# A change to a kernel

A Trainium2 kernel in raw Bass. Each change is traced through the code before it is run; then its result is given, and at the end why.

## The inputs

From the reference program:

~~~python
kernel_name = 'mk_xattn_ffn_d2_seqx_r8_c143a3'
~~~

The reference program's inputs, by name, type and shape:

~~~text
x: float32 [2, 256, 128]
ctx_1024: float32 [2, 512, 128]
mask_BxS2_bf1: bool [2, 512]
L0_xattn_Wq: float32 [128, 128]
L0_xattn_Wk: float32 [128, 128]
L0_xattn_Wv: float32 [128, 128]
L0_xattn_Wo: float32 [128, 128]
L0_xattn_bo: float32 [128]
L0_ffn_W_router: float32 [128, 8]
L0_ffn_b_router: float32 [8]
L0_ffn_W1: float32 [8, 128, 512]
L0_ffn_b1: float32 [8, 512]
L0_ffn_W2: float32 [8, 512, 128]
L0_ffn_b2: float32 [8, 128]
L1_xattn_cos: float32 [512, 32]
L1_xattn_sin: float32 [512, 32]
L1_xattn_ln_lat_g: float32 [128]
L1_xattn_ln_lat_b: float32 [128]
L1_xattn_ln_ctx_g: float32 [128]
L1_xattn_ln_ctx_b: float32 [128]
L1_xattn_Wq: float32 [128, 1024]
L1_xattn_Wkv: float32 [128, 2048]
L1_xattn_Wo: float32 [1024, 128]
L1_xattn_bo: float32 [128]
L1_ffn_weight: float32 [128, 128]
L1_ffn_bias: float32 [128]
~~~

## The kernel

This version passes the check below. Parts that the changes do not touch are left out, as marked.

~~~python
import math
from contextlib import ExitStack
import numpy as np
import concourse.bass as bass
from concourse import mybir
P = 128
B, S, S2, D = 2, 256, 512, 128
T, C = B * S, B * S2
TT, CT = T // P, C // P
QT, KT = S // P, S2 // P
H = 16
DK0 = D // H
DK1 = 64
HALF = DK1 // 2
PAIRS = H // 2
G = H // 4
E, FF, FT = 8, 4 * D, 4
NPART = 3
ROWS = NPART * NPART * DK0
MASK_ROW = ROWS
MAX_ROW = 96
NEG = 1.0e10
EPS = 1e-5
CLIP = 11.0
RING = 8
RING1 = 6
EARLY = 4
UNITS = B * H
ONE_ONE = float(np.uint32(0x3F803F80).view(np.float32))
MAGIC = 1.5 * 2.0 ** 23
def build(nc, a, out):
    f32, f32r, bf16, u8 = mybir.dt.float32, mybir.dt.float32r, mybir.dt.bfloat16, mybir.dt.uint8
    ALU, ACT, AX = mybir.AluOpType, mybir.ActivationFunctionType, mybir.AxisListType
    ctx = ExitStack()
    with ctx:
        def sb(name, shape, dt=f32):
            return ctx.enter_context(nc.sbuf_tensor(name, shape, dt))
        def over(name, shape, dt, offset):
            return nc.alloc_sbuf_tensor_at(name, shape, dt, offset=offset)
        def next_at():
            return (nc.sbuf_base + 31) // 32 * 32
        def sem(name):
            return ctx.enter_context(nc.semaphore(name))
        k_scr = nc.dram_tensor("k_scr", (B, NPART, P, S2), bf16, kind="Internal").ap()
        q_scr = nc.dram_tensor("q_scr", (B, NPART, P, S), bf16, kind="Internal").ap()
        m_scr = nc.dram_tensor("m_scr", (NPART, C), bf16, kind="Internal").ap()
        reg_k_at = next_at()
        reg_k = sb("reg_k", [P, 8192])
        Ks = reg_k[:, :].bitcast(bf16).rearrange("p (b h t) -> p b h t", b=B, h=H)
        kst0 = over("kst0", [P, H, S2], f32r, reg_k_at)
        reg_q = sb("reg_q", [P, 4096])
        Qs = reg_q[:, :].bitcast(bf16).rearrange("p (b h t) -> p b h t", b=B, h=H)
        rk1 = reg_q[:, :].rearrange("p (g h t) -> p g h t", g=G, h=2)
        wo1 = reg_q[:, 0:PAIRS * D].rearrange("p (a d) -> p a d", a=PAIRS)
        reg_p = sb("reg_p", [P, RING * 1024])
        prob = reg_p[:, :].rearrange("p (r n) -> p r n", r=RING)
        rot = reg_p[:, :].rearrange("p (r h w n) -> p r h w n", r=G, h=2, w=2)
        kround = reg_p[:, 6144:8192].rearrange("p (r n) -> p r n", r=4)
# ... lines 59 to 73 left out
        oT1 = reg_z[:, :].rearrange("p (b a t) -> p b a t", b=B, a=PAIRS)
        w1_at = next_at()
        w1 = sb("w1", [P, E, FF])
        w2_at = next_at()
        w2 = sb("w2", [P, E, FT, D])
        wv1 = reg_p[:, 7168:8192]
        kst1 = [over(f"kst1_{i}", [P, H // 2, S2], f32r, at) for i, at in enumerate((w1_at, w2_at))]
        v1 = sb("v1", [P, CT, H * DK1])
        v0 = sb("v0", [P, CT, H, DK0 + 1])
        ctx_tok = sb("ctx_tok", [P, CT, D])
        wq1 = ctx_tok[:, :, :].rearrange("p c d -> p (c d)")
        ctxT = sb("ctxT", [P, C])
        x = sb("x", [P, TT, D])
        xb = sb("xb", [P, TT, D])
        y = sb("y", [P, TT, D])
        yT = sb("yT", [P, T])
        l0w = sb("l0w", [P, 4, D])
        wk1_at = next_at()
        wk1 = sb("wk1", [P, 2 * G, P])
        sums = ctxT[:, :].rearrange("p (r q) -> p r q", r=4)
        half_sums = v0[:, :, :, :].rearrange("p c h d -> p (c h d)")[:, 0:2 * S].rearrange("p (k q) -> p k q", k=2)
        reg_r_at = next_at()
        reg_r = sb("reg_r", [P, 2 * S2])
        cosT, sinT = reg_r[:, 0:S2], reg_r[:, S2:2 * S2]
        qq = [over(f"qq{i}", [P, 2, 2 * S], f32r, at) for i, at in enumerate((wk1_at, reg_r_at))]
# ... lines 99 to 111 left out
        ones = sb("ones", [P, P])
# ... lines 113 to 125 left out
        rs1 = sb("rs1", [P, 2, S])
# ... lines 127 to 138 left out
        st2 = [ctx.enter_context(nc.psum_tensor(f"st{i}", [P, 1024], f32)) for i in range(2)]
        b4, b5, b6, b7 = (ctx.enter_context(nc.psum_tensor(f"b{i}", [P, 512], f32)) for i in (4, 5, 6, 7))
        bank = [st2[0][:, 0:512], st2[0][:, 512:1024], st2[1][:, 0:512], st2[1][:, 512:1024],
                b4[:, :], b5[:, :], b6[:, :], b7[:, :]]
# ... lines 143 to 163 left out
        misc_ps, misc_done = sem("misc_ps"), sem("misc_done")
        mt_parts = sem("mt_parts")
        max_rows = [sem(f"max_rows{q}") for q in range(2 * B)]
        st_ps, st_exp = sem("st_ps"), sem("st_exp")
        clipped, summed = sem("clipped"), sem("summed")
# ... lines 169 to 171 left out
        h_ps, h_sb, y_ps, y_acc = sem("h_ps"), sem("h_sb"), sem("y_ps"), sem("y_acc")
        rot_m, rkey_sb = sem("rot_m"), sem("rkey_sb")
        kh_sb, kl_sb = sem("kh_sb"), sem("kl_sb")
        kst_out = [[sem(f"kst{b}_out{i}") for i in range(2)] for b in range(B)]
        xbias, x_new = sem("xbias"), sem("x_new")
        q1_ps, qh_sb, ql_sb = sem("q1_ps"), sem("qh_sb"), sem("ql_sb")
        pv1, o1_sb = sem("pv1"), sem("o1_sb")
# ... lines 179 to 182 left out
        order = []
        maxima = [("mx", q, i) for q in range(2 * B) for i in range(H)]
        def next_maxima(n):
            for _ in range(min(n, len(maxima))):
                order.append(maxima.pop(0))
                if order[-1][2] == 1 and order[-1][1]:
                    order.append(("mt", order[-1][1] - 1))
            if order[-1][0] == "st" and ("mt", 2 * B - 1) not in order:
                order.append(("mt", 2 * B - 1))
# ... lines 192 to 211 left out
        kp_at = {1: 0, 2: 1, 4: 2, 6: 3, 9: 4, 10: 5, 11: 6, 12: 7}
        for n in range(B * E):
# ... lines 214 to 220 left out
            if kp_at.get(n - 1, G) < G:
                order.append(("ks", kp_at[n - 1]))
# ... lines 223 to 228 left out
            if n >= B * E - 2:
                order.append(("q1", n - B * E + 2))
        for n in range(UNITS // 2):
            for e in range(2):
                order.append(("s1", 2 * n + e))
                if n == 0 and e == 0:
                    order.append(("ln1", 1, 0))
            if n + 2 < UNITS // 2:
                order.append(("q1", n + 2))
            if n < 2:
                order.append(("ln1", 1, n + 1))
            if n:
                order.append(("o1", n - 1))
            if n < G:
                order.append(("ks", G + n))
            if n == 2:
                order.append(("l1t", 1))
            if n == PAIRS + 2:
                order.append(("w1o", 0))
        order += [("w1p", 0, 3), ("o1", UNITS // 2 - 1), ("w1p", 3, PAIRS - 1), ("w1o", 1)]
        misc = {}
        norm = {}
        for item in order:
# ... lines 252 to 255 left out
        def key_parts(i):
            if i < G:
                return rot[:, i, :, 1, :], rot[:, i, :, 0, :]
            i -= G
            return kround[:, 2 * (i % 2):2 * (i % 2) + 2, :], rk1[:, i // 2 * 2:i // 2 * 2 + 2, i % 2, :]
        def stacked(b, h):
            return kst0[:, h, :] if b == 0 else kst1[h // (H // 2)][:, h % (H // 2), :]
        def stacked_half(b, g, j, part, half):
            r = part * DK1 + half * HALF
            if b == 0:
                return kst0[r:r + HALF, 4 * g + j:4 * g + j + 5:4, :].bitcast(f32)
            return kst1[g // 2][r:r + HALF, j:j + 5:4, :].bitcast(f32)
        @block.sync
        def _(sp):
            def load(dst, src, s):
                sp.dma_start(dst, src).then_inc(s, 16)
# ... lines 272 to 287 left out
                def stack_keys(i):
                    r = i * NPART * DK0
                    sp.dma_start(Ks[r:r + NPART * DK0, b, :, :],
                                 k_scr[b].rearrange("j (d h) t -> (j d) h t", h=H)).then_inc(stack[b], 16)
                def stack_queries(i):
                    r = i * NPART * DK0
                    sp.dma_start(Qs[r:r + NPART * DK0, b, :, :].rearrange("p h t -> p (h t)"),
                                 q_scr[b, i].rearrange("(d h) t -> d (h t)", h=H)[None, :, :]
                                 .broadcast_to([NPART, DK0, H * S])).then_inc(stack[b], 16)
# ... lines 297 to 333 left out
            sp.dma_start(wq1, a["wq1"]).then_inc(in_wq, 16)
            sp.wait_ge(st_ps, UNITS)
            for i in range(G // 2):
                sp.wait_ge(kl_sb, 2 * i + 2)
                for half in range(2):
                    for part in range(2):
                        for j in range(4):
                            sp.dma_start(stacked_half(0, 2 * i, j, part, half),
                                         rot[HALF * j:HALF * (j + 1), 2 * i:2 * i + 2, half, 1 - part, :]
                                         ).then_inc(kst_out[0][i], 16)
            sp.wait_ge(h_ps, B * E * FT)
            sp.wait_ge(y_ps, B * E)
            for i in range(G):
                sp.wait_ge(kl_sb, G + i + 1)
                for part in range(2):
                    for j in range(4):
                        sp.dma_start(stacked_half(1, i // 2 * 2, j, part, i % 2),
                                     key_parts(G + i)[part][HALF * j:HALF * (j + 1), :, :]).then_inc(kst_out[1][i % 2], 16)
# ... lines 352 to 358 left out
        def _(pool):
            steps = [0]
            def link(ins):
                steps[0] += 1
                ins.then_inc(pool_step, 1)
                pool.wait_ge(pool_step, steps[0])
# ... lines 365 to 376 left out
            def power(tiles, first=CT):
                powers[0] += 1
                pool.wait_ge(stats, powers[0])
                nc.gpsimd.tensor_tensor(rstd[:, first:first + tiles], ve[:, first:first + tiles],
                                        mhalf[:, :].broadcast_to([P, tiles]), ALU.pow).then_inc(pow_done, 1)
# ... lines 382 to 402 left out
            for item in order:
# ... lines 404 to 421 left out
                elif kind == "kp":
                    n = item[1]
                    pool.wait_ge(rot_m, n + 1)
                    for half, op in ((0, ALU.subtract), (1, ALU.add)):
                        src = rot[:, n % G, half, :, :]
                        dst = src[:, 0, :] if n < G else rk1[:, n - G, half, :]
                        nc.gpsimd.tensor_tensor(dst, src[:, 0, :], src[:, 1, :], op).then_inc(rkey_sb, 1)
                elif kind == "s1":
                    u = item[1]
                    pool.wait_ge(clipped, u + 1)
                    if u:
                        pool.wait_ge(summed, u)
                    p4 = prob[:, u % RING1, :].rearrange("p (k q) -> p k q", k=KT)
                    link(nc.gpsimd.tensor_tensor(half_sums, p4[:, 0:2, :], p4[:, 2:4, :], ALU.add))
                    if u >= 4:
                        pool.wait_ge(pv1, (u - 4) // 2 + 1)
                    nc.gpsimd.tensor_tensor(sums[:, u % 4, :], half_sums[:, 0, :], half_sums[:, 1, :],
                                            ALU.add).then_inc(summed, 1)
# ... lines 440 to 446 left out
        def _(act):
            def load(dst, src, s):
                act.dma_start(dst, src).then_inc(s, 16)
            load(lncol[:, :], a["lncol"], in_cols)
            def values(n):
                act.wait_ge(v1_ps, n + 1)
                nc.scalar.activation(v1[:, n // 2, 512 * (n % 2):512 * (n % 2) + 512], bank[n % 4],
                                     ACT.Copy).then_inc(v1_sb, 1)
# ... lines 455 to 473 left out
            for item in order:
# ... lines 475 to 502 left out
                elif kind == "l1t":
                    b = item[1]
                    act.wait_ge(misc_ps, misc[item])
                    nc.scalar.activation(yT[:, b * S:(b + 1) * S], bank[7][:, 0:S], ACT.Identity,
                                         scale=lncol[:, 0:1], bias=lncol[:, 1:2]).then_inc(misc_done, 1)
                elif kind == "ks":
                    i = item[1]
                    act.wait_ge(rkey_sb, 2 * i + 2 if i < G else 2 * B * G)
                    if i >= G + 2:
                        act.wait_ge(kst_out[1][i % 2], 16 * 8)
                    rounded, rest = key_parts(i)
                    nc.scalar.activation(rounded.bitcast(f32r), rest, ACT.Copy).then_inc(kh_sb, 1)
                elif kind == "q1":
                    n = item[1]
                    act.wait_ge(q1_ps, n + 1)
                    if n >= 2:
                        act.wait_ge(st_ps, UNITS + 2 * n - 2)
                    nc.scalar.activation(qq[n % 2][:, 0, :], bank[6], ACT.Copy).then_inc(qh_sb, 1)
                elif kind == "s1":
                    u = item[1]
                    act.wait_ge(st_ps, UNITS + u + 1)
                    if u >= RING1:
                        act.wait_ge(pv1, (u - RING1) // 2 + 1)
                        act.wait_ge(summed, u - RING1 + 1)
                    elif u == 0:
                        act.wait_ge(rkey_sb, 2 * B * G)
                    nc.scalar.activation(prob[:, u % RING1, :], st2[u % 2][:, :], ACT.Exp,
                                         scale=DK1 ** -0.5).then_inc(st_exp, 1)
        @block.vector
        def _(dve):
            steps = [0]
            def link(ins):
                steps[0] += 1
                ins.then_inc(dve_step, 1)
                dve.wait_ge(dve_step, steps[0])
            norms = [0]
            def norm_stats(src, first, tiles, at=CT):
                for t in range(tiles):
                    last = nc.vector.bn_stats(st[:, at + t, :], src[:, first + t, :])
                link(last)
                for t in range(tiles):
                    last = nc.vector.bn_aggr(mv[:, at + t, :], st[:, at + t, :])
                link(last)
                nc.vector.tensor_scalar_add(ve[:, at:at + tiles], mv[:, at:at + tiles, 1], EPS).then_inc(stats, 1)
                norms[0] += 1
            def norm_apply(dst, src, first, tiles):
                dve.wait_ge(pow_done, norms[0])
                for t in range(tiles):
                    last = nc.vector.tensor_scalar(dst[:, first + t, :], src[:, first + t, :], mv[:, CT + t, 0:1],
                                                   rstd[:, CT + t:CT + t + 1], ALU.subtract, ALU.mult)
                last.then_inc(normed, 1)
            def layer_norm(dst, src, first, tiles):
                norm_stats(src, first, tiles)
                norm_apply(dst, src, first, tiles)
            def split(dst, src, tmp):
                link(nc.vector.tensor_copy(dst[0], src))
                link(nc.vector.tensor_tensor(tmp, src, dst[0], ALU.subtract))
                link(nc.vector.tensor_copy(dst[1], tmp))
                return nc.vector.tensor_tensor(dst[2], tmp, dst[1], ALU.subtract)
            def take(item):
                dve.wait_ge(misc_ps, misc[item])
# ... lines 564 to 589 left out
            for item in order:
# ... lines 591 to 617 left out
                elif kind in ("wo", "w1o"):
# ... lines 619 to 623 left out
                    if item == ("w1o", 1):
                        for t in range(QT):
                            last = nc.vector.tensor_tensor(x[:, b * QT + t, :], bank[7 - t][:, 0:D], xb[:, b * QT + t, :],
# ... lines 627 to 694 left out
                elif kind == "kp":
# ... lines 696 to 698 left out
                    if n >= G:
                        dve.wait_ge(kst_out[0][(n - G) // 2], 16 * 16)
# ... lines 701 to 704 left out
                    nc.vector.tensor_tensor(r[:, 0, 0, :], bank[6], cosT, ALU.mult)
                    nc.vector.tensor_tensor(r[:, 1, 1, :], bank[6], sinT, ALU.mult).then_inc(rot_m, 1)
                elif kind == "ks":
                    i = item[1]
                    dve.wait_ge(kh_sb, i + 1)
                    rounded, rest = key_parts(i)
                    nc.vector.tensor_tensor(rest, rest, rounded, ALU.subtract).then_inc(kl_sb, 1)
                elif kind == "q1":
                    n = item[1]
                    dve.wait_ge(qh_sb, n + 1)
                    nc.vector.tensor_tensor(qq[n % 2][:, 1, :], bank[6], qq[n % 2][:, 0, :].bitcast(f32),
                                            ALU.subtract).then_inc(ql_sb, 1)
# ... lines 717 to 724 left out
                elif kind == "s1":
                    u = item[1]
                    dve.wait_ge(st_exp, UNITS + u + 1)
                    nc.vector.tensor_scalar(prob[:, u % RING1, :], prob[:, u % RING1, :], math.exp(-CLIP),
                                            math.exp(CLIP), ALU.max, ALU.min).then_inc(clipped, 1)
                elif kind == "o1":
                    n = item[1]
                    dve.wait_ge(pv1, n + 1)
                    link(nc.vector.reciprocal(rs1[:, n % 2, :], bank[4 + n % 2][:, S:2 * S]))
                    nc.vector.tensor_tensor(oT1[:, n // PAIRS, n % PAIRS, :],
                                            bank[4 + n % 2][:, 0:S], rs1[:, n % 2, :], ALU.mult).then_inc(o1_sb, 1)
                    if n == 3:
                        nc.vector.tensor_reduce(sc[:, 1:2], wf[:, :], AX.X, ALU.add,
                                                apply_absolute_value=True).then_inc(sc_sb, 1)
                    elif n == UNITS // 2 - 1:
# ... lines 740 to 758 left out
        def _(pe):
            def mm(o, l, r, start=True, stop=True):
                return nc.tensor.matmul(o, l, r, start=start, stop=stop)
            def transposes(src, first, tiles, dst):
                for t in range(tiles):
                    last = nc.tensor.transpose(dst[:, t * P:(t + 1) * P], src[:, first + t, :], ident[:, :])
                return last
            def values(n):
                if n >= 4:
                    pe.wait_ge(v1_sb, n - 3)
                mm(bank[n % 4], ctxT[:, (n // 2) * P:(n // 2 + 1) * P],
                   wv1[:, 512 * (n % 2):512 * (n % 2) + 512]).then_inc(v1_ps, 1)
            def free(item):
                if misc[item] > 1:
                    pe.wait_ge(misc_done, misc[item] - 1)
# ... lines 774 to 796 left out
            for item in order:
# ... lines 798 to 800 left out
                if kind == "v1":
# ... lines 802 to 861 left out
                elif kind in ("yt", "l1t"):
                    b = item[1]
                    pe.wait_ge(normed, norm[("wo", b) if kind == "yt" else ("ln1", b, 2)])
                    transposes(y, b * QT, QT, bank[7]).then_inc(misc_ps, 1)
                elif kind == "rt":
# ... lines 867 to 919 left out
                elif kind == "q1":
                    n = item[1]
                    b, p = n // PAIRS, n % PAIRS
                    if p == 0:
                        pe.wait_ge(misc_done, misc[("l1t", b)])
                        pe.wait_ge(in_wq, 16)
                    if n:
                        pe.wait_ge(ql_sb, n)
                    else:
                        pe.wait_ge(rot_m, B * G)
                    for e in range(2):
                        for twice in range(2):
                            w = (2 * p + e) * DK1
                            last = mm(bank[6][twice * DK1:(twice + 1) * DK1, e * S:(e + 1) * S], wq1[:, w:w + DK1],
                                      yT[:, b * S:(b + 1) * S])
                    last.then_inc(q1_ps, 1)
                elif kind == "s1":
                    u = item[1]
                    b, h = u // H, u % H
                    if u % 2 == 0:
                        pe.wait_ge(ql_sb, u // 2 + 1)
                    if u == 0:
                        pe.wait_ge(h_sb, B * E * FT)
                    if h == 0:
                        for i in range(2):
                            pe.wait_ge(kst_out[b][i], 16 * 16)
                    if u >= 2:
                        pe.wait_ge(st_exp, UNITS + u - 1)
                    for k in range(KT):
                        for part in range(2):
                            last = mm(st2[u % 2][:, k * S:(k + 1) * S], stacked(b, h)[:, k * P:(k + 1) * P],
                                      qq[u // 2 % 2][:, part, (h % 2) * S:(h % 2 + 1) * S], start=(part == 0), stop=(part == 1))
                    last.then_inc(st_ps, 1)
                elif kind == "o1":
                    n = item[1]
                    b, p = n // PAIRS, n % PAIRS
                    pe.wait_ge(clipped, 2 * n + 2)
                    if n >= 2:
                        pe.wait_ge(o1_sb, n - 1)
                    elif n == 0:
                        pe.wait_ge(y_acc, B * E)
                    dst = bank[4 + n % 2]
                    for k in range(KT):
                        for e in range(2):
                            h = 2 * p + e
                            mm(dst[64 * e:64 * e + 64, 0:S], v1[:, b * KT + k, h * DK1:(h + 1) * DK1],
                               prob[:, (2 * n + e) % RING1, k * S:(k + 1) * S], start=(k == 0), stop=(k == KT - 1))
                    pe.wait_ge(summed, 2 * n + 2)
                    for e in range(2):
                        last = mm(dst[64 * e:64 * e + 64, S:2 * S], ones[:, 0:64], sums[:, (2 * n + e) % 4, :])
                    last.then_inc(pv1, 1)
                elif kind == "w1p":
                    pe.wait_ge(misc_done, misc[("w1o", 1)] - 1)
                    pe.wait_ge(ql_sb, UNITS // 2)
                    pe.wait_ge(o1_sb, PAIRS + item[2])
                    for t in range(QT):
                        for p in range(item[1], item[2]):
                            mm(bank[7 - t][:, 0:D], oT1[:, 1, p, t * P:(t + 1) * P], wo1[:, p, :],
                               start=(p == 0), stop=False)
                elif kind == "w1o":
                    b = item[1]
                    if b == 0:
                        pe.wait_ge(in_wo, 16)
                        pe.wait_ge(sc_sb, 1)
                        mm(bank[7][:, S:S + 1], ones[:, :], sc[:, 1:2])
                    pe.wait_ge(o1_sb, PAIRS * (b + 1))
                    for t in range(QT):
                        if b == 1:
                            p = PAIRS - 1
                            last = mm(bank[7 - t][:, 0:D], oT1[:, b, p, t * P:(t + 1) * P], wo1[:, p, :], start=False)
# ... lines 990 to 1007 left out
def kernel(**inputs):
# ... lines 1009 to 1012 left out
    wkv = v["L1_xattn_Wkv"]
    wk = wkv[:, :H * DK1].reshape(D, G, 4, 2, 32).transpose(0, 1, 3, 2, 4).reshape(D, H * DK1)
    arrays = {
# ... lines 1016 to 1028 left out
        "wq1": v["L1_xattn_Wq"], "wk1": wk, "wv1": wkv[:, H * DK1:], "wo1": v["L1_xattn_Wo"],
# ... lines 1030 to 1033 left out
    aps = {n: nc.dram_tensor("in_" + n, a.shape, mybir.dt.from_np(a.dtype), kind="ExternalInput").ap()
           for n, a in arrays.items()}
    out = nc.dram_tensor("out_0", (TT, P, D), mybir.dt.float32, kind="ExternalOutput").ap()
# ... lines 1037 to 1040 left out
~~~

## The check

Each version is built for the chip and then run in the instruction-level simulator with its race detector on. The run must end, and the outputs must be finite and agree with the reference within bounds. A version can fail by a data race, a semaphore race, a deadlock, NaN or inf, wrong values, a read of memory that it has not written, or a refusal by the build. The simulator fills memory that was never written with NaN and refuses most reads of bytes that still belong to an earlier tile.

## Change 1, to the kernel above

~~~diff
--- before.py
+++ after.py
@@ -23,31 +23,27 @@
 EPS = 1e-5
 CLIP = 11.0
 RING = 8
-RING1 = 6
+RING1 = 8
+GROUPS = B * G
 EARLY = 4
 UNITS = B * H
 ONE_ONE = float(np.uint32(0x3F803F80).view(np.float32))
 MAGIC = 1.5 * 2.0 ** 23
 def build(nc, a, out):
-    f32, f32r, bf16, u8 = mybir.dt.float32, mybir.dt.float32r, mybir.dt.bfloat16, mybir.dt.uint8
+    f32, bf16, u8 = mybir.dt.float32, mybir.dt.bfloat16, mybir.dt.uint8
     ALU, ACT, AX = mybir.AluOpType, mybir.ActivationFunctionType, mybir.AxisListType
     ctx = ExitStack()
     with ctx:
         def sb(name, shape, dt=f32):
             return ctx.enter_context(nc.sbuf_tensor(name, shape, dt))
-        def over(name, shape, dt, offset):
-            return nc.alloc_sbuf_tensor_at(name, shape, dt, offset=offset)
-        def next_at():
-            return (nc.sbuf_base + 31) // 32 * 32
         def sem(name):
             return ctx.enter_context(nc.semaphore(name))
         k_scr = nc.dram_tensor("k_scr", (B, NPART, P, S2), bf16, kind="Internal").ap()
         q_scr = nc.dram_tensor("q_scr", (B, NPART, P, S), bf16, kind="Internal").ap()
         m_scr = nc.dram_tensor("m_scr", (NPART, C), bf16, kind="Internal").ap()
-        reg_k_at = next_at()
         reg_k = sb("reg_k", [P, 8192])
         Ks = reg_k[:, :].bitcast(bf16).rearrange("p (b h t) -> p b h t", b=B, h=H)
-        kst0 = over("kst0", [P, H, S2], f32r, reg_k_at)
+        kst = reg_k[:, :].rearrange("p (b a t) -> p b a t", b=B, a=PAIRS)
         reg_q = sb("reg_q", [P, 4096])
         Qs = reg_q[:, :].bitcast(bf16).rearrange("p (b h t) -> p b h t", b=B, h=H)
         rk1 = reg_q[:, :].rearrange("p (g h t) -> p g h t", g=G, h=2)
@@ -55,7 +51,6 @@
         reg_p = sb("reg_p", [P, RING * 1024])
         prob = reg_p[:, :].rearrange("p (r n) -> p r n", r=RING)
         rot = reg_p[:, :].rearrange("p (r h w n) -> p r h w n", r=G, h=2, w=2)
-        kround = reg_p[:, 6144:8192].rearrange("p (r n) -> p r n", r=4)
         qz = reg_p[:, 0:512].rearrange("p (t d) -> p t d", t=TT)
         qzb = reg_p[:, 512:768].bitcast(bf16).rearrange("p (t d) -> p t d", t=TT)
         qzT = reg_p[:, 768:1024].bitcast(bf16)
@@ -72,12 +67,10 @@
         o0 = reg_z[:, 0:2048].rearrange("p (g q) -> p g q", g=B * G)
         hT = reg_z[:, 2048:4096].rearrange("p (r f t) -> p r f t", r=2, f=FT)
         oT1 = reg_z[:, :].rearrange("p (b a t) -> p b a t", b=B, a=PAIRS)
-        w1_at = next_at()
         w1 = sb("w1", [P, E, FF])
-        w2_at = next_at()
+        hsum = w1[:, :, :]
         w2 = sb("w2", [P, E, FT, D])
         wv1 = reg_p[:, 7168:8192]
-        kst1 = [over(f"kst1_{i}", [P, H // 2, S2], f32r, at) for i, at in enumerate((w1_at, w2_at))]
         v1 = sb("v1", [P, CT, H * DK1])
         v0 = sb("v0", [P, CT, H, DK0 + 1])
         ctx_tok = sb("ctx_tok", [P, CT, D])
@@ -88,14 +81,10 @@
         y = sb("y", [P, TT, D])
         yT = sb("yT", [P, T])
         l0w = sb("l0w", [P, 4, D])
-        wk1_at = next_at()
         wk1 = sb("wk1", [P, 2 * G, P])
-        sums = ctxT[:, :].rearrange("p (r q) -> p r q", r=4)
-        half_sums = v0[:, :, :, :].rearrange("p c h d -> p (c h d)")[:, 0:2 * S].rearrange("p (k q) -> p k q", k=2)
-        reg_r_at = next_at()
         reg_r = sb("reg_r", [P, 2 * S2])
         cosT, sinT = reg_r[:, 0:S2], reg_r[:, S2:2 * S2]
-        qq = [over(f"qq{i}", [P, 2, 2 * S], f32r, at) for i, at in enumerate((wk1_at, reg_r_at))]
+        qp = reg_r[:, :].rearrange("p (r a q) -> p r a q", r=2, a=2)
         maskb = sb("maskb", [P, C], u8)
         mask16 = sb("mask16", [16, C // 16], u8)
         mval = sb("mval", [16, 2, C // 16])
@@ -171,11 +160,10 @@
         rt_lg, rt_ex, rt_w = sem("rt_lg"), sem("rt_ex"), sem("rt_w")
         h_ps, h_sb, y_ps, y_acc = sem("h_ps"), sem("h_sb"), sem("y_ps"), sem("y_acc")
         rot_m, rkey_sb = sem("rot_m"), sem("rkey_sb")
-        kh_sb, kl_sb = sem("kh_sb"), sem("kl_sb")
         kst_out = [[sem(f"kst{b}_out{i}") for i in range(2)] for b in range(B)]
         xbias, x_new = sem("xbias"), sem("x_new")
-        q1_ps, qh_sb, ql_sb = sem("q1_ps"), sem("qh_sb"), sem("ql_sb")
-        pv1, o1_sb = sem("pv1"), sem("o1_sb")
+        q1_ps, q1_sb = sem("q1_ps"), sem("q1_sb")
+        pv1, s1_ps, rs_sb, o1_sb = sem("pv1"), sem("s1_ps"), sem("rs_sb"), sem("o1_sb")
         sc_ps, sc_sb = sem("sc_ps"), sem("sc_sb")
         qz_sb, qz_ps, qzT_sb, f_ps, fin = (sem(n) for n in ("qz_sb", "qz_ps", "qzT_sb", "f_ps", "fin"))
         stored = sem("stored")
@@ -218,34 +206,35 @@
             if n in kp_at:
                 order.append(("kp", kp_at[n]))
             order.append(("yy", n))
-            if kp_at.get(n - 1, G) < G:
-                order.append(("ks", kp_at[n - 1]))
             if n < E:
                 order.append(left.pop(0))
             if E - 1 <= n < E + 2:
                 order.append(("ln1", 0, n - E + 1))
             if n == E + 2:
                 order.append(("l1t", 0))
-            if n >= B * E - 2:
-                order.append(("q1", n - B * E + 2))
-        for n in range(UNITS // 2):
-            for e in range(2):
-                order.append(("s1", 2 * n + e))
-                if n == 0 and e == 0:
-                    order.append(("ln1", 1, 0))
-            if n + 2 < UNITS // 2:
-                order.append(("q1", n + 2))
-            if n < 2:
-                order.append(("ln1", 1, n + 1))
-            if n:
-                order.append(("o1", n - 1))
-            if n < G:
-                order.append(("ks", G + n))
-            if n == 2:
+            if n == B * E - 1:
+                order.append(("q1", 0))
+        for g in range(GROUPS):
+            order.append(("s1", 2 * g))
+            if g == 0:
+                order.append(("ln1", 1, 0))
+            if g + 1 < GROUPS:
+                order.append(("q1", g + 1))
+            if g:
+                order.append(("o1", g - 1, 0))
+            else:
+                order.append(("ln1", 1, 1))
+            order.append(("s1", 2 * g + 1))
+            if g:
+                order += [("o1", g - 1, 1), ("os", g - 1), ("nrm", g - 1)]
+            else:
+                order.append(("ln1", 1, 2))
+            if g == 1:
                 order.append(("l1t", 1))
-            if n == PAIRS + 2:
+            if g == G + 1:
                 order.append(("w1o", 0))
-        order += [("w1p", 0, 3), ("o1", UNITS // 2 - 1), ("w1p", 3, PAIRS - 1), ("w1o", 1)]
+        last = GROUPS - 1
+        order += [("os", last), ("w1p", 0, 4), ("o1", last, 0), ("w1p", 4, 6), ("o1", last, 1), ("nrm", last), ("w1o", 1)]
         misc = {}
         norm = {}
         for item in order:
@@ -253,18 +242,10 @@
                 misc[item] = len(misc) + 1
             if item[0] in ("wo", "w1o") or item[0] == "ln1" and item[2]:
                 norm[item] = 2 + len(norm)
-        def key_parts(i):
-            if i < G:
-                return rot[:, i, :, 1, :], rot[:, i, :, 0, :]
-            i -= G
-            return kround[:, 2 * (i % 2):2 * (i % 2) + 2, :], rk1[:, i // 2 * 2:i // 2 * 2 + 2, i % 2, :]
-        def stacked(b, h):
-            return kst0[:, h, :] if b == 0 else kst1[h // (H // 2)][:, h % (H // 2), :]
-        def stacked_half(b, g, j, part, half):
-            r = part * DK1 + half * HALF
-            if b == 0:
-                return kst0[r:r + HALF, 4 * g + j:4 * g + j + 5:4, :].bitcast(f32)
-            return kst1[g // 2][r:r + HALF, j:j + 5:4, :].bitcast(f32)
+        def rotated(n):
+            return rot[:, n, :, 0, :] if n < G else rk1[:, n - G, :, :]
+        def shipped(i, half):
+            return rot[:, 2 * i:2 * i + 2, half, 0, :] if i < G // 2 else rk1[:, 2 * i - G:2 * i - G + 2, half, :]
         @block.sync
         def _(sp):
             def load(dst, src, s):
@@ -333,22 +314,14 @@
             sp.wait_ge(tr, 3)
             sp.dma_start(wq1, a["wq1"]).then_inc(in_wq, 16)
             sp.wait_ge(st_ps, UNITS)
-            for i in range(G // 2):
-                sp.wait_ge(kl_sb, 2 * i + 2)
+            for i in range(G):
+                b, a0 = i // (G // 2), 4 * (i % (G // 2))
+                sp.wait_ge(rkey_sb, 2 * (2 * i + 2))
                 for half in range(2):
-                    for part in range(2):
-                        for j in range(4):
-                            sp.dma_start(stacked_half(0, 2 * i, j, part, half),
-                                         rot[HALF * j:HALF * (j + 1), 2 * i:2 * i + 2, half, 1 - part, :]
-                                         ).then_inc(kst_out[0][i], 16)
-            sp.wait_ge(h_ps, B * E * FT)
-            sp.wait_ge(y_ps, B * E)
-            for i in range(G):
-                sp.wait_ge(kl_sb, G + i + 1)
-                for part in range(2):
                     for j in range(4):
-                        sp.dma_start(stacked_half(1, i // 2 * 2, j, part, i % 2),
-                                     key_parts(G + i)[part][HALF * j:HALF * (j + 1), :, :]).then_inc(kst_out[1][i % 2], 16)
+                        r = j % 2 * DK1 + half * HALF
+                        sp.dma_start(kst[r:r + HALF, b, a0 + j // 2:a0 + j // 2 + 3:2, :],
+                                     shipped(i, half)[HALF * j:HALF * (j + 1), :, :]).then_inc(kst_out[b][i % 2], 16)
             for i in range(2):
                 sp.wait_ge(kst_out[1][i], 16 * 8)
             sp.dma_start(wo1, a["wo1"].rearrange("(a p) d -> p a d", p=P)).then_inc(in_wo, 16)
@@ -424,19 +397,7 @@
                     pool.wait_ge(rot_m, n + 1)
                     for half, op in ((0, ALU.subtract), (1, ALU.add)):
                         src = rot[:, n % G, half, :, :]
-                        dst = src[:, 0, :] if n < G else rk1[:, n - G, half, :]
-                        nc.gpsimd.tensor_tensor(dst, src[:, 0, :], src[:, 1, :], op).then_inc(rkey_sb, 1)
-                elif kind == "s1":
-                    u = item[1]
-                    pool.wait_ge(clipped, u + 1)
-                    if u:
-                        pool.wait_ge(summed, u)
-                    p4 = prob[:, u % RING1, :].rearrange("p (k q) -> p k q", k=KT)
-                    link(nc.gpsimd.tensor_tensor(half_sums, p4[:, 0:2, :], p4[:, 2:4, :], ALU.add))
-                    if u >= 4:
-                        pool.wait_ge(pv1, (u - 4) // 2 + 1)
-                    nc.gpsimd.tensor_tensor(sums[:, u % 4, :], half_sums[:, 0, :], half_sums[:, 1, :],
-                                            ALU.add).then_inc(summed, 1)
+                        nc.gpsimd.tensor_tensor(rotated(n)[:, half, :], src[:, 0, :], src[:, 1, :], op).then_inc(rkey_sb, 1)
                 elif kind == "w1o":
                     b = item[1]
                     power(QT)
@@ -505,29 +466,24 @@
                     act.wait_ge(misc_ps, misc[item])
                     nc.scalar.activation(yT[:, b * S:(b + 1) * S], bank[7][:, 0:S], ACT.Identity,
                                          scale=lncol[:, 0:1], bias=lncol[:, 1:2]).then_inc(misc_done, 1)
-                elif kind == "ks":
-                    i = item[1]
-                    act.wait_ge(rkey_sb, 2 * i + 2 if i < G else 2 * B * G)
-                    if i >= G + 2:
-                        act.wait_ge(kst_out[1][i % 2], 16 * 8)
-                    rounded, rest = key_parts(i)
-                    nc.scalar.activation(rounded.bitcast(f32r), rest, ACT.Copy).then_inc(kh_sb, 1)
                 elif kind == "q1":
+                    g = item[1]
+                    act.wait_ge(q1_ps, g + 1)
+                    if g >= 2:
+                        act.wait_ge(st_ps, UNITS + 4 * (g - 1))
+                    nc.scalar.activation(qp[:, g % 2, :, :], bank[6].rearrange("p (a q) -> p a q", a=2),
+                                         ACT.Copy).then_inc(q1_sb, 1)
+                elif kind == "s1":
                     n = item[1]
-                    act.wait_ge(q1_ps, n + 1)
-                    if n >= 2:
-                        act.wait_ge(st_ps, UNITS + 2 * n - 2)
-                    nc.scalar.activation(qq[n % 2][:, 0, :], bank[6], ACT.Copy).then_inc(qh_sb, 1)
-                elif kind == "s1":
-                    u = item[1]
-                    act.wait_ge(st_ps, UNITS + u + 1)
-                    if u >= RING1:
-                        act.wait_ge(pv1, (u - RING1) // 2 + 1)
-                        act.wait_ge(summed, u - RING1 + 1)
-                    elif u == 0:
+                    if n == 0:
                         act.wait_ge(rkey_sb, 2 * B * G)
-                    nc.scalar.activation(prob[:, u % RING1, :], st2[u % 2][:, :], ACT.Exp,
-                                         scale=DK1 ** -0.5).then_inc(st_exp, 1)
+                    for u in (2 * n, 2 * n + 1):
+                        act.wait_ge(st_ps, UNITS + u + 1)
+                        if u >= RING1:
+                            act.wait_ge(pv1, (u - RING1) // 4 + 1)
+                            act.wait_ge(summed, u - RING1 + 1)
+                        nc.scalar.activation(prob[:, u % RING1, :], st2[u % 2][:, :], ACT.Exp,
+                                             scale=DK1 ** -0.5).then_inc(st_exp, 1)
         @block.vector
         def _(dve):
             steps = [0]
@@ -623,7 +579,7 @@
                         nc.vector.tensor_scalar_mul(sc[:, 2:3], bank[7][:, S:S + 1], 1.0 / (D * D))
                     if item == ("w1o", 1):
                         for t in range(QT):
-                            last = nc.vector.tensor_tensor(x[:, b * QT + t, :], bank[7 - t][:, 0:D], xb[:, b * QT + t, :],
+                            last = nc.vector.tensor_tensor(x[:, b * QT + t, :], bank[2 * t][:, 0:D], xb[:, b * QT + t, :],
                                                            ALU.add)
                         last.then_inc(misc_done, 1)
                     else:
@@ -704,16 +660,6 @@
                     nc.vector.tensor_tensor(r[:, 1, 0, :], bank[7], cosT, ALU.mult).then_inc(misc_done, 1)
                     nc.vector.tensor_tensor(r[:, 0, 0, :], bank[6], cosT, ALU.mult)
                     nc.vector.tensor_tensor(r[:, 1, 1, :], bank[6], sinT, ALU.mult).then_inc(rot_m, 1)
-                elif kind == "ks":
-                    i = item[1]
-                    dve.wait_ge(kh_sb, i + 1)
-                    rounded, rest = key_parts(i)
-                    nc.vector.tensor_tensor(rest, rest, rounded, ALU.subtract).then_inc(kl_sb, 1)
-                elif kind == "q1":
-                    n = item[1]
-                    dve.wait_ge(qh_sb, n + 1)
-                    nc.vector.tensor_tensor(qq[n % 2][:, 1, :], bank[6], qq[n % 2][:, 0, :].bitcast(f32),
-                                            ALU.subtract).then_inc(ql_sb, 1)
                 elif kind == "ln1":
                     _, b, i = item
                     if i:
@@ -723,20 +669,31 @@
                     if i < 2:
                         norm_stats(y if i else x, b * QT, QT)
                 elif kind == "s1":
-                    u = item[1]
-                    dve.wait_ge(st_exp, UNITS + u + 1)
-                    nc.vector.tensor_scalar(prob[:, u % RING1, :], prob[:, u % RING1, :], math.exp(-CLIP),
-                                            math.exp(CLIP), ALU.max, ALU.min).then_inc(clipped, 1)
-                elif kind == "o1":
                     n = item[1]
-                    dve.wait_ge(pv1, n + 1)
-                    link(nc.vector.reciprocal(rs1[:, n % 2, :], bank[4 + n % 2][:, S:2 * S]))
-                    nc.vector.tensor_tensor(oT1[:, n // PAIRS, n % PAIRS, :],
-                                            bank[4 + n % 2][:, 0:S], rs1[:, n % 2, :], ALU.mult).then_inc(o1_sb, 1)
-                    if n == 3:
+                    if n == 0:
+                        dve.wait_ge(h_ps, B * E * FT)
+                    for u in (2 * n, 2 * n + 1):
+                        dve.wait_ge(st_exp, UNITS + u + 1)
+                        nc.vector.tensor_scalar(prob[:, u % RING1, :], prob[:, u % RING1, :], math.exp(-CLIP),
+                                                math.exp(CLIP), ALU.max, ALU.min).then_inc(clipped, 1)
+                        dve.wait_ge(clipped, u + 1)
+                        if u >= RING1:
+                            dve.wait_ge(s1_ps, (u - RING1) // 4 + 1)
+                        nc.vector.tensor_tensor(hsum[:, u % RING1, :], prob[:, u % RING1, 0:2 * S],
+                                                prob[:, u % RING1, 2 * S:4 * S], ALU.add).then_inc(summed, 1)
+                elif kind == "nrm":
+                    g = item[1]
+                    dve.wait_ge(s1_ps, g + 1)
+                    nc.vector.reciprocal(rs1[:, g % 2, :], bank[7][:, 0:S]).then_inc(rs_sb, 1)
+                    dve.wait_ge(rs_sb, g + 1)
+                    dve.wait_ge(pv1, g + 1)
+                    nc.vector.tensor_tensor(oT1[:, g // G, 2 * (g % G):2 * (g % G) + 2, :],
+                                            bank[4 + g % 2].rearrange("p (a q) -> p a q", a=2),
+                                            rs1[:, g % 2, None, :].broadcast_to([P, 2, S]), ALU.mult).then_inc(o1_sb, 1)
+                    if g == 1:
                         nc.vector.tensor_reduce(sc[:, 1:2], wf[:, :], AX.X, ALU.add,
                                                 apply_absolute_value=True).then_inc(sc_sb, 1)
-                    elif n == UNITS // 2 - 1:
+                    elif g == GROUPS - 2:
                         nc.vector.tensor_scalar_mul(sc[:, 4:5], sc[:, 2:3], 0.5)
                         link(nc.vector.tensor_scalar_mul(sc[:, 5:6], sc[:, 2:3], -0.5))
                         link(nc.vector.tensor_scalar(qw[:, 1, :], wf[:, :], sc[:, 5:6], None, ALU.is_lt))
@@ -794,10 +751,12 @@
             for n in range(EARLY):
                 values(n)
             mx = 0
+            sums_out, misc_out = 0, 0
             for item in order:
                 kind = item[0]
                 if item in misc:
                     free(item)
+                    misc_out += 1
                 if kind == "v1":
                     values(item[1])
                 elif kind == "mx":
@@ -862,6 +821,8 @@
                 elif kind in ("yt", "l1t"):
                     b = item[1]
                     pe.wait_ge(normed, norm[("wo", b) if kind == "yt" else ("ln1", b, 2)])
+                    if sums_out:
+                        pe.wait_ge(rs_sb, sums_out)
                     transposes(y, b * QT, QT, bank[7]).then_inc(misc_ps, 1)
                 elif kind == "rt":
                     b = item[1]
@@ -918,75 +879,87 @@
                         last = mm(bank[6 + part], wk1[:, 2 * g + part, :], ctxT[:, b * S2:(b + 1) * S2])
                     last.then_inc(misc_ps, 1)
                 elif kind == "q1":
+                    g = item[1]
+                    b = g // G
+                    if g % G == 0:
+                        pe.wait_ge(misc_done, misc[("l1t", b)])
+                    if g:
+                        pe.wait_ge(q1_sb, g)
+                    else:
+                        pe.wait_ge(in_wq, 16)
+                        pe.wait_ge(rot_m, B * G)
+                    for i in range(2):
+                        w = (2 * (g % G) + i) * P
+                        last = mm(bank[6][:, i * S:(i + 1) * S], wq1[:, w:w + P], yT[:, b * S:(b + 1) * S])
+                    last.then_inc(q1_ps, 1)
+                elif kind == "s1":
                     n = item[1]
                     b, p = n // PAIRS, n % PAIRS
+                    pe.wait_ge(q1_sb, n // 2 + 1)
+                    if n == 0:
+                        pe.wait_ge(h_sb, B * E * FT)
+                    else:
+                        pe.wait_ge(st_exp, UNITS + 2 * n)
                     if p == 0:
-                        pe.wait_ge(misc_done, misc[("l1t", b)])
-                        pe.wait_ge(in_wq, 16)
-                    if n:
-                        pe.wait_ge(ql_sb, n)
-                    else:
-                        pe.wait_ge(rot_m, B * G)
-                    for e in range(2):
-                        for twice in range(2):
-                            w = (2 * p + e) * DK1
-                            last = mm(bank[6][twice * DK1:(twice + 1) * DK1, e * S:(e + 1) * S], wq1[:, w:w + DK1],
-                                      yT[:, b * S:(b + 1) * S])
-                    last.then_inc(q1_ps, 1)
-                elif kind == "s1":
-                    u = item[1]
-                    b, h = u // H, u % H
-                    if u % 2 == 0:
-                        pe.wait_ge(ql_sb, u // 2 + 1)
-                    if u == 0:
-                        pe.wait_ge(h_sb, B * E * FT)
-                    if h == 0:
                         for i in range(2):
-                            pe.wait_ge(kst_out[b][i], 16 * 16)
-                    if u >= 2:
-                        pe.wait_ge(st_exp, UNITS + u - 1)
-                    for k in range(KT):
-                        for part in range(2):
-                            last = mm(st2[u % 2][:, k * S:(k + 1) * S], stacked(b, h)[:, k * P:(k + 1) * P],
-                                      qq[u // 2 % 2][:, part, (h % 2) * S:(h % 2 + 1) * S], start=(part == 0), stop=(part == 1))
-                    last.then_inc(st_ps, 1)
-                elif kind == "o1":
-                    n = item[1]
-                    b, p = n // PAIRS, n % PAIRS
-                    pe.wait_ge(clipped, 2 * n + 2)
-                    if n >= 2:
-                        pe.wait_ge(o1_sb, n - 1)
-                    elif n == 0:
-                        pe.wait_ge(y_acc, B * E)
-                    dst = bank[4 + n % 2]
+                            pe.wait_ge(kst_out[b][i], 16 * 8)
                     for k in range(KT):
                         for e in range(2):
-                            h = 2 * p + e
-                            mm(dst[64 * e:64 * e + 64, 0:S], v1[:, b * KT + k, h * DK1:(h + 1) * DK1],
-                               prob[:, (2 * n + e) % RING1, k * S:(k + 1) * S], start=(k == 0), stop=(k == KT - 1))
-                    pe.wait_ge(summed, 2 * n + 2)
-                    for e in range(2):
-                        last = mm(dst[64 * e:64 * e + 64, S:2 * S], ones[:, 0:64], sums[:, (2 * n + e) % 4, :])
-                    last.then_inc(pv1, 1)
+                            r = slice(e * DK1, (e + 1) * DK1)
+                            last = mm(st2[e][:, k * S:(k + 1) * S], kst[r, b, p, k * P:(k + 1) * P],
+                                      qp[r, n // 2 % 2, n % 2, :])
+                            if k == KT - 1:
+                                last.then_inc(st_ps, 1)
+                elif kind == "o1":
+                    _, g, half = item
+                    b = g // G
+                    if half == 0:
+                        pe.wait_ge(clipped, 4 * g + 4)
+                        if g >= 2:
+                            pe.wait_ge(o1_sb, g - 1)
+                        elif g == 0:
+                            pe.wait_ge(y_acc, B * E)
+                    for k in range(KT):
+                        for j in range(4):
+                            v = (4 * (g % G) + j) * DK1 + half * HALF
+                            last = mm(bank[4 + g % 2][HALF * j:HALF * (j + 1), half * S:(half + 1) * S],
+                                      v1[:, b * KT + k, v:v + HALF], prob[:, (4 * g + j) % RING1, k * S:(k + 1) * S],
+                                      start=(k == 0), stop=(k == KT - 1))
+                    if half == 1:
+                        last.then_inc(pv1, 1)
+                elif kind == "os":
+                    g = item[1]
+                    pe.wait_ge(summed, 4 * g + 4)
+                    if g:
+                        pe.wait_ge(rs_sb, g)
+                    pe.wait_ge(misc_done, misc_out)
+                    for k in range(2):
+                        for j in range(4):
+                            last = mm(bank[7][HALF * j:HALF * (j + 1), 0:S], ones[:, 0:HALF],
+                                      hsum[:, (4 * g + j) % RING1, k * S:(k + 1) * S], start=(k == 0), stop=(k == 1))
+                    last.then_inc(s1_ps, 1)
+                    sums_out += 1
                 elif kind == "w1p":
                     pe.wait_ge(misc_done, misc[("w1o", 1)] - 1)
-                    pe.wait_ge(ql_sb, UNITS // 2)
-                    pe.wait_ge(o1_sb, PAIRS + item[2])
+                    pe.wait_ge(st_exp, 2 * UNITS)
+                    pe.wait_ge(o1_sb, GROUPS - 1)
                     for t in range(QT):
                         for p in range(item[1], item[2]):
-                            mm(bank[7 - t][:, 0:D], oT1[:, 1, p, t * P:(t + 1) * P], wo1[:, p, :],
+                            mm(bank[2 * t][:, 0:D], oT1[:, 1, p, t * P:(t + 1) * P], wo1[:, p, :],
                                start=(p == 0), stop=False)
                 elif kind == "w1o":
                     b = item[1]
                     if b == 0:
                         pe.wait_ge(in_wo, 16)
+                        pe.wait_ge(rs_sb, sums_out)
                         pe.wait_ge(sc_sb, 1)
                         mm(bank[7][:, S:S + 1], ones[:, :], sc[:, 1:2])
-                    pe.wait_ge(o1_sb, PAIRS * (b + 1))
+                    pe.wait_ge(o1_sb, G * (b + 1))
                     for t in range(QT):
                         if b == 1:
-                            p = PAIRS - 1
-                            last = mm(bank[7 - t][:, 0:D], oT1[:, b, p, t * P:(t + 1) * P], wo1[:, p, :], start=False)
+                            for p in range(PAIRS - 2, PAIRS):
+                                last = mm(bank[2 * t][:, 0:D], oT1[:, b, p, t * P:(t + 1) * P], wo1[:, p, :],
+                                          start=False, stop=(p == PAIRS - 1))
                             continue
                         for p in range(PAIRS):
                             last = mm(bank[7][:, t * D:(t + 1) * D], oT1[:, b, p, t * P:(t + 1) * P], wo1[:, p, :],
@@ -1011,6 +984,7 @@
     v = {n: np.asarray(a) for n, a in inputs.items()}
     dh = np.arange(D).reshape(H, DK0).T.reshape(-1)
     wkv = v["L1_xattn_Wkv"]
+    wo = v["L1_xattn_Wo"].reshape(G, 4, 2, HALF, D).transpose(0, 2, 1, 3, 4).reshape(H * DK1, D)
     wk = wkv[:, :H * DK1].reshape(D, G, 4, 2, 32).transpose(0, 1, 3, 2, 4).reshape(D, H * DK1)
     arrays = {
         "x": v["x"].reshape(TT, P, D),
@@ -1026,7 +1000,7 @@
         "wr": v["L0_ffn_W_router"], "w1": v["L0_ffn_W1"], "w2": v["L0_ffn_W2"],
         "b1": v["L0_ffn_b1"].reshape(E, FT, P).transpose(2, 0, 1), "b2": v["L0_ffn_b2"],
         "cosT": v["L1_xattn_cos"].T, "sinT": v["L1_xattn_sin"].T,
-        "wq1": v["L1_xattn_Wq"], "wk1": wk, "wv1": wkv[:, H * DK1:], "wo1": v["L1_xattn_Wo"],
+        "wq1": v["L1_xattn_Wq"], "wk1": wk, "wv1": wkv[:, H * DK1:], "wo1": wo,
         "wf": v["L1_ffn_weight"].T,
     }
     arrays = {n: np.ascontiguousarray(a) for n, a in arrays.items()}
~~~

### Trace

1. The diff, hunk by hunk.
- Constants: `RING1` 6 to 8, new `GROUPS` = B*G = 8, no `f32r`, no `over`/`next_at`.
- SBUF: `kst` [P,2,8,512] over `reg_k` replaces `kst0`/`kst1`; `hsum` over `w1`; `qp` [P,2,2,256] over `reg_r` replaces `qq`; `kround`, `sums`, `half_sums` go.
- Semaphores: `kh_sb`, `kl_sb`, `qh_sb`, `ql_sb` go; `q1_sb`, `s1_ps`, `rs_sb` arrive.
- Order: `ks` items go; `s1` becomes a head pair, `q1` a four-head group, `o1` two halves, plus `os` and `nrm`.
- Helpers `rotated` and `shipped`.
- Sync: key DMAs, 8 per pair of groups, each into `kst_out[b][i % 2]`.
- Pool: `kp` through `rotated`; the softmax sums leave.
- Scalar: `q1` copies bank 6 to `qp`; `s1` does two exps.
- Vector: `w1o` reads banks 0 and 2; `ks`/`q1` go; `s1` clips and adds; `nrm` is new.
- PE: `l1t`, `q1`, `s1`, `o1`, `os`, `w1p`, `w1o`.
- Host: `wo` permuted rows.

2. Key DMAs, count first. For i = 0: b = 0, a0 = 0, two halves times four j gives 8 DMAs, each `.then_inc(kst_out[b][i % 2], 16)`. So `kst_out[0][0]` ends at 128. For i = 1 `kst_out[0][1]` also ends at 128. For i = 2, 3 the batch is 1, and `kst_out[1][0]` and `kst_out[1][1]` end at 128 each. The old text had the extra `for part in range(2)`, hence 16 DMAs and 256.

3. Who waits on these. PE `s1` now asks `pe.wait_ge(kst_out[b][i], 16 * 8)`, which is 128 and agrees. Sync asks `sp.wait_ge(kst_out[1][i], 16 * 8)`, 128, before `wo1` overwrites the `rk1` bytes; it agrees and now covers all the reads. The removed `ks` block on Scalar had a third wait, gone with its block. A fourth stands in the Vector `kp` block: `if n >= G: dve.wait_ge(kst_out[0][(n - G) // 2], 16 * 16)`.

4. Was that fourth wait altered? The hunk before it is `@@ -623,7 +579,7 @@`, a shift of 44 lines; the next is `@@ -704,16 +660,6 @@`, also a shift of 44, and starts after it. Nothing between is altered, so the wait still asks for 256.

5. Can anything else raise `kst_out[0][0]` to 256? The passing version had 16 DMAs of 16 on it and PE waited for exactly `16 * 16`; the printed DMAs supplied all of it. The diff adds no other increment. The semaphore is stuck at 128 after its eight DMAs.

6. When Vector meets it. `kp_at` puts `("kp", 4)` at n = 9. For kp 0 to 3 the branch is skipped, `rot_m` reaches 4 and Pool raises `rkey_sb` to 8. Sync passes `rkey_sb >= 4` and `>= 8` and issues the batch 0 keys. At kp 4, n - G = 0, Vector waits for 256 on a semaphore whose last value is 128. Vector's stream goes no further.

7. Does the stall spread or is it a local delay? Pool at kp 4 waits for `rot_m >= 5`, which only Vector raises. Sync at i = 2 waits for `rkey_sb >= 12`, with 8 there. PE `q1` 0 needs `rot_m >= B * G` = 8. No engine holds an increment that frees Vector, so the hang is certain on every schedule that reaches kp 4.

8. Could a race come first in the changed part before kp 4? The DMAs into `kst` overwrite `Ks`; Sync first waits `st_ps >= UNITS`, so PE has finished its 32 first-layer units, which were the last readers of `Ks`. The source `rot[:, 2i:2i+2, half, 0, :]` is written by Pool under `rotated(n)` and `rkey_sb >= 4`, then 8, covers both groups and both halves. Destination rows r = (j % 2)*64 + half*32 and planes a0 + j//2 with step 2 are disjoint for the eight DMAs: j = 0 rows 0 and 32, planes 0, 2; j = 3 rows 64 and 96, planes 1, 3. Closed.

9. Could the build refuse first? `hsum` is [P,8,512], the shape of `w1`, fp32; the Vector adds take two SBUF inputs both starting at partition 0. `qp` covers 1024 columns of `reg_r` exactly. PE outputs start at partitions 0, 32, 64, 96 with 32 columns, positions the Trainium skill lists as legal. `nrm` reads one PSUM tensor per instruction. Total space does not grow. Host parts partly left out: kernel; the `wo` permutation is printed and follows the oT1 row order (j, then half-within-group planes). No refusal is visible.

10. The remaining places, briefly. Ring of 8: exp u = 8 waits `pv1 >= 1` and `summed >= 1`; `o1` (0,1) precedes `s1` 4 in the order. `hsum` slot 0 is reused at u = 8 after `s1_ps >= 1`, and `os` 0 comes before `s1` 4 too. `hsum` over `w1`: Vector waits `h_ps >= 64`. `qp` over `cosT`/`sinT`: PE `q1` 0 waits `rot_m >= 8`, which follows the last reads. prob over `rot`/`wv1`: Scalar waits `rkey_sb >= 16`, and its `st_ps` wait follows PE's wait for the batch 0 key DMAs. `w1p` in banks 0 and 2 waits `st_exp >= 64`. None of these is reached past the stall.

11. Weighing. One fault is certain: the key DMAs per group pair halved from 16 to 8, two waits follow that count, and the Vector `kp` wait does not. It is met at kp 4, inside the first layer's expert loop, before any of the new `q1`, `s1`, `o1`, `os` and `nrm` code can run. No race or refusal was found ahead of it. The forecast is that Vector waits for 256 with 128 available and the run hangs.

Verdict before the run: it deadlocks (chance of passing: 2 in 100).

### Result

The version deadlocked.

~~~text
DeadlockException: Deadlock detected!
simulate(): machine quiescent with 18 timeline(s) still parked — deadlock:
  core 0 I-1192: parked on SemWait { wait: SyncWait { sync_type: semaphore, id: 163, ant_name: Some("kst0_out0"), wait_mode: sem_ge_imm, wait_value: Some(256), wait_reg: None }, receive_overhead_ns: 11 }
  core 0 I-149: parked on SemWait { wait: SyncWait { sync_type: semaphore, id: 162, ant_name: Some("rkey_sb"), wait_mode: sem_ge_imm, wait_value: Some(12), wait_reg: None }, receive_overhead_ns: 0 }
  core 0 I-2316: parked on SemWait { wait: SyncWait { sync_type: semaphore, id: 141, ant_name: Some("misc_done"), wait_mode: sem_ge_imm, wait_value: Some(25), wait_reg: None }, receive_overhead_ns: 12 }
  core 0 I-260: parked on SemWait { wait: SyncWait { sync_type: semaphore, id: 161, ant_name: Some("rot_m"), wait_mode: sem_ge_imm, wait_value: Some(5), wait_reg: None }, receive_overhead_ns: 35 }
[cut]
~~~

## Trying a fix

Steps 3 to 6 found it: `kst0_out0` waits for 256, while eight DMAs of 16 give 128; `rot_m` 5 and `rkey_sb` 12 follow. The message is cut. The `kp` wait must ask `16 * 8`, as the other printed `kst_out` waits already do.

~~~diff
--- before.py
+++ after.py
@@ -654,5 +654,5 @@
                         dve.wait_ge(in_rope, 16 * 8)
                     if n >= G:
-                        dve.wait_ge(kst_out[0][(n - G) // 2], 16 * 16)
+                        dve.wait_ge(kst_out[0][(n - G) // 2], 16 * 8)
                     r = rot[:, n % G, :, :, :]
                     take(item)
~~~

The count 128 is the whole total of each batch 0 semaphore, so Vector passes only when all eight reads of its two `rot` groups have finished, and the overwrite stays guarded. The risk is the attention code that the hang hid: the bank 7 hand-over, the rings of 8 and the head order in `wo`. Their printed waits and indices agree; the tail that is left out remains a small risk. Chance of passing: 85 in 100.

The patched version passed the check.

The run confirms that with the wait at 128 the version ends with correct outputs and no reported race; it was not run on a chip. The patch cures the fault: Vector still waits for all eight DMAs that read the two `rot` groups. It gives up no overlap and no part of the change, and no other printed `kst_out` wait needs mending. The forecast's small risk in the left-out tail did not show.

## Why change 1 failed

A wait for at least a count can pass only if the increments that can come before it reach that count, and it guards a buffer only if it takes in every read of the bytes to be overwritten that nothing else orders before the overwrite. Both limits come from the Sync loop that issues the key DMAs. Before the change sixteen DMAs met the same Vector line.

A chip would hang too (not run): the Trainium skill's page on debugging hangs lists unsatisfiable semaphore waits as a cause.

The trace in hindsight. Steps 2 to 6 decided it, with the unchanged line established by equal hunk shifts. Step 7's Pool and Sync waits both appear in the message. Step 5's "The diff adds no other increment" holds, but that no left-out line raises the semaphore rested on unprinted lines; the parked wait settles it. Steps 8 to 10 named no second fault, and the pass of the patched version supports that in the simulator only.

To carry over. When a change alters how many DMAs increment a semaphore, list every wait on that semaphore across all engines, including waits outside the diff that guard buffer reuse, and recompute each against the increments that can now arrive before it and the accesses that it has to cover.
